# A change to a kernel

A Trainium2 kernel in Tile for eight cores. Each change is traced through the code before it is run; then its result is given, and at the end why.

## The inputs

From the reference program:

~~~python
kernel_name = 'mk_sandwich_d1_jaxref_r4_fd27de'
_drawn_inputs = setup_float32
def setup_float32(seed: int=0):
    np.random.seed(seed)
    _w = jnp.asarray
    def _L0_attn_setup():
        import jax, jax.numpy as jnp
        import numpy as np
        key = jax.random.key(0)
        k1, k2, k3 = jax.random.split(key, 3)
        B, L, D = (8, 1024, 256)
        s = 1.0 / np.sqrt(D)
        return {'x': jax.random.normal(k1, (B, L, D), dtype=jnp.float32), 'Wg': jax.random.normal(k2, (D, D), dtype=jnp.float32) * s, 'bg': jnp.zeros((D,), dtype=jnp.float32), 'Wo': jax.random.normal(k3, (D, D), dtype=jnp.float32) * s, 'bo': jnp.zeros((D,), dtype=jnp.float32)}
    _L0_attn_in = _L0_attn_setup()
    def _L0_ffn_setup():
        import jax, jax.numpy as jnp
        import numpy as np
        E = 8
        C = 320
        D = 256
        H = 1024
        B, S = (4, 512)
        key = jax.random.key(0)
        ks = jax.random.split(key, 12)
        sc = 0.02
        return {'input': jax.random.normal(ks[0], (B, S, D), jnp.float32), 'router_w': jax.random.normal(ks[1], (D, E), jnp.float32) * sc, 'router_b': jnp.zeros((E,), jnp.float32), 'w1': jax.random.normal(ks[2], (E, D, H), jnp.float32) * sc, 'b1': jnp.zeros((E, H), jnp.float32), 'w2': jax.random.normal(ks[3], (E, H, D), jnp.float32) * sc, 'b2': jnp.zeros((E, D), jnp.float32), 'ow1': jax.random.normal(ks[4], (D, H), jnp.float32) * sc, 'ob1': jnp.zeros((H,), jnp.float32), 'ow2': jax.random.normal(ks[5], (H, D), jnp.float32) * sc, 'ob2': jnp.zeros((D,), jnp.float32)}
    _L0_ffn_in = _L0_ffn_setup()
    _d = {'L0_attn_x': _L0_attn_in['x'], 'L0_attn_Wg': _L0_attn_in['Wg'], 'L0_attn_bg': _L0_attn_in['bg'], 'L0_attn_Wo': _L0_attn_in['Wo'], 'L0_attn_bo': _L0_attn_in['bo'], 'L0_ffn_router_w': _L0_ffn_in['router_w'], 'L0_ffn_router_b': _L0_ffn_in['router_b'], 'L0_ffn_w1': _L0_ffn_in['w1'], 'L0_ffn_b1': _L0_ffn_in['b1'], 'L0_ffn_w2': _L0_ffn_in['w2'], 'L0_ffn_b2': _L0_ffn_in['b2'], 'L0_ffn_ow1': _L0_ffn_in['ow1'], 'L0_ffn_ob1': _L0_ffn_in['ob1'], 'L0_ffn_ow2': _L0_ffn_in['ow2'], 'L0_ffn_ob2': _L0_ffn_in['ob2']}
    _x0 = _d['L0_attn_x']
    _d['L0_attn_x'] = jax.random.normal(jax.random.fold_in(jax.random.key(0), 1), (16, 1024, 256), dtype=_x0.dtype)
    del _x0
    return _d
def setup_float32(seed=0):
    import zlib
    import numpy as np
    out = dict(_drawn_inputs(seed))
    spreads = {'L0_attn_bg': (0.0, 0.1),
     'L0_attn_bo': (0.0, 0.1),
     'L0_ffn_router_b': (0.0, 0.1),
     'L0_ffn_b1': (0.0, 0.1),
     'L0_ffn_b2': (0.0, 0.1),
     'L0_ffn_ob1': (0.0, 0.1),
     'L0_ffn_ob2': (0.0, 0.1)}
    factors = {}
    for name, (base, spread) in spreads.items():
        noise = np.random.default_rng([zlib.crc32(name.encode()), seed]).standard_normal(out[name].shape)
        drawn = base * np.exp(spread * noise) if base else spread * noise
        out[name] = jnp.asarray(drawn.astype(out[name].dtype))
    for name, factor in factors.items():
        out[name] = (out[name] * factor).astype(out[name].dtype)
    return out
def setup_inputs():
    return {k: jnp.asarray(v).astype(jnp.bfloat16) for k, v in setup_float32(0).items()}
~~~

## The kernel

This version passes the check below. Parts that the changes do not touch are left out, as marked.

~~~python
import numpy as np
import ml_dtypes
import concourse.bass as bass
import concourse.tile as tile
from concourse import libnrt, mybir
F32 = mybir.dt.float32
BF = mybir.dt.bfloat16
F16 = mybir.dt.float16
I32 = mybir.dt.int32
ALU = mybir.AluOpType
ACTF = mybir.ActivationFunctionType
AX = mybir.AxisListType
# ... lines 13 to 19 left out
D = 256
H = 1024
E = 8
C = 320
NT = 16
NQ = 4
TQ = 4
EPS = 1e-5
# ... lines 28 to 33 stand in the diff
    def __init__(self, ready, slots):
        self.ops, self.ready, self.slots = [], ready, slots
        self.writers, self.where = {}, {}
# ... lines 37 to 102 stand in the diff
                    t_alloc = max(t_alloc, b[0])
                if not ok:
# ... lines 105 to 143 stand in the diff
    return {}
def kernel(tc, ins, outs):
# ... lines 146 to 172 left out
    disp = nc.dram_tensor("disp_buf", [E * C, D], F16)
# ... lines 174 to 176 left out
    with (
        tc.tile_pool(name="const", bufs=1) as cp,
# ... lines 179 to 181 left out
    ):
# ... lines 183 to 204 left out
        brow = cp.tile([128, 776], F16, name="brow")
# ... lines 206 to 225 left out
        e016 = k16[:, 384:512]
        ow1 = cp.tile([128, 2, H], BF, name="ow1")
# ... lines 228 to 230 left out
        w1 = cp.tile([128, 2, H], BF, name="w1")
        w2 = cp.tile([128, 8, D], BF, name="w2")
# ... lines 233 to 246 left out
        epsc = cp.tile([128, 1], F32, name="epsc")
        nc.vector.memset(epsc[:], EPS)
        warm = cp.tile([128, 1], F32, name="warm")
        nc.scalar.activation(warm[:], epsc[:], ACTF.Sigmoid)
        mhalf = cp.tile([128, TQ], F32, name="mhalf")
        nc.vector.memset(mhalf[:], -0.5)
        zer = kp.tile([128, 8], F32, name="zer")
        nc.vector.memset(zer[:], 0.0)
# ... lines 255 to 260 stand in the diff
        wgT = cp.tile([128, 2, D], BF, name="wgT")
        woT = cp.tile([128, 2, D], F16, name="woT")
        bT = cp.tile([128, 18], F32, name="bT")
# ... lines 264 to 268 left out
        junkA = cp.tile([128, D], BF, name="junkA")
# ... lines 270 to 272 left out
        x2 = kp.tile([128, NT, D], F32, name="x2")
        xf = kp.tile([128, 8, D], F16, name="xf")
        xfT = [kp.tile([128, 2, 512], F16, name=f"xfT{q}") for q in range(NQ)]
        oh = kp.tile([128, NT, E], F16, name="oh")
        eix = kp.tile([128, NT], F32, name="eix")
        rkl = kp.tile([128, NT], F32, name="rkl")
        sloti = kp.tile([128, 8], I32, name="sloti")
        st = kp.tile([128, NT, 6], F32, name="st1")
# ... lines 281 to 287 stand in the diff
        aa = [kp.tile([128, 2, 512], F16, name=f"a{q}") for q in range(NQ)]
        bb = [kp.tile([128, 2, 512], F16, name=f"b{q}") for q in range(NQ)]
        xnT_ = [kp.tile([128, 2, 512], F16, name=f"xnT{q}") for q in range(2)]
        xn_ = [kp.tile([128, TQ, D], F16, name=f"xn{k}") for k in range(2)]
        dg_ = [kp.tile([128, TQ, 128], F16, name=f"dg{k}") for k in range(2)]
# ... lines 293 to 301 left out
        ) as cc:
            P = Plan(
                ready=dict(
                    x0=12450, x1=13400, x2=14600, x3=15800, k16=11000, kbf=12700, wgr=13800, wor=15000, bcol=16000,
                    brb=17300, kf=17800, rw=18500, ow2r=20500, ow1=26100, w1=27600, w2=29200, go=11000,
                ),
                slots=dict(ps=8, hO=2, xn=2, xnT=2, dg=2),
# ... lines 309 to 314 stand in the diff
                return banks[P.where[tok]][:].bitcast(dt)
            def copy(e, out, in_):
                if e == "A":
                    nc.scalar.copy(out=out, in_=in_)
                else:
                    nc.vector.tensor_copy(out=out, in_=in_)
            def av(n, a=0, v=0):
                return {"A": 52 + 0.832 * n + a, "V": 100 + 1.04 * n + v}
# ... lines 323 to 331 left out
            G = nc.gpsimd
            T = nc.tensor
            S = nc.scalar
# ... lines 335 to 369 left out
            def f_wo(e, k):
                src = ps16("pto", BF)[:, k * 256 : (k + 1) * 256]
# ... lines 372 to 377 left out
            def center(n, lo, tok):
                v = brb[0:1, lo : lo + D]
                chain(
                    "V",
                    [
                        (335, lambda e: V.bn_stats(out=bst[:, n, :], in_=v)),
                        (75, lambda e: V.bn_aggr(out=bmv[:, n, :], in_=bst[:, n, :])),
                        (
                            200,
                            lambda e: V.tensor_scalar(
                                out=brow[0:1, lo : lo + D], in0=v, scalar1=bmv[0:1, n, 0:1], scalar2=None,
                                op0=ALU.subtract,
                            ),
                        ),
                    ],
# ... lines 393 to 398 stand in the diff
            items = []
            n = 128
            a, b = ow2r[:, :, 0:n], ow2r[:, :, n : 2 * n]
            durs = {128: 2071, 64: 1217, 32: 679, 16: 409, 8: 275, 4: 207, 2: 174, 1: 168}
            while n >= 1:
                dst = tr[:, :, 0:n] if n > 1 else wm[:].unsqueeze(2)
# ... lines 405 to 415 left out
                    lambda e, m=m: (G if e == "P" else V).tensor_tensor(
                        out=ow2[:, m : m + 2, :], in0=ow2r[:, m : m + 2, :],
                        in1=wm[:, m : m + 2].unsqueeze(2).broadcast_to([128, 2, D]), op=ALU.subtract,
                    ),
# ... lines 420 to 432 left out
            def scaled_transpose(name, src_tok, src, dg_tok, dst, w):
                for k in range(2):
                    def f(e, k=k):
                        o = ps(f"{name}{k}")
                        for i in range(TQ):
                            T.matmul(
                                o[:, i * 128 : (i + 1) * 128], lhsT=src()[:, i, k * 128 : (k + 1) * 128],
                                rhs=dg_[P.where[dg_tok]][:, i, :], start=True, stop=True,
                            )
                    op("PE", 330, f, r=[src_tok, dg_tok], w=[f"{name}{k}"], alloc=[("ps", f"{name}{k}")])
                    op(
                        av(512), 0, lambda e, k=k: copy(e, dst()[:, k, :], ps(f"{name}{k}")),
# ... lines 445 to 467 stand in the diff
                    return xnT_[P.where[f"xnT{q}"]]
                if q < 2:
                    for i in range(TQ):
                        j = q * TQ + i
                        op(
# ... lines 473 to 479 left out
                            alloc=[("xn", f"xn{q}")] if not i else [],
                        )
                        op(
# ... lines 483 to 486 left out
                            alloc=[("ps", f"ptx{q}")] if not i else [],
# ... lines 488 to 490 left out
                    for k in range(2):
                        op(
# ... lines 493 to 496 left out
                            alloc=[("xnT", f"xnT{q}")] if not k else [],
                        )
                else:
                    for i in range(TQ):
                        j = q * TQ + i
                        op(
                            {"P": 445, "V": 256}, 0,
                            lambda e, i=i, j=j: (G if e == "P" else V).tensor_scalar(
                                out=xnq()[:, i, :], in0=xs[:, j, :], scalar1=1.0, scalar2=nm3[:, j : j + 1],
                                op0=ALU.mult, op1=ALU.add,
                            ),
                            r=[f"x{q}", f"nm{q}"] + ([f"xnA{q}"] if i else []),
                            w=[f"xn{q}"] + ([f"xnA{q}"] if not i else []),
                            alloc=[("xn", f"xn{q}")] if not i else [],
                        )
                    op("P", 995, lambda e: f_diag(e, f"dgx{q}", rs[:, qs]), r=[f"rs{q}", "k16"], w=[f"dgx{q}"], alloc=[("dg", f"dgx{q}")])
                    for k in range(2):
# ... lines 514 to 520 left out
                        op("PE", 330, f, r=[f"xn{q}", f"dgx{q}"], w=[f"pty{q}{k}"], alloc=[("ps", f"pty{q}{k}")])
                        op(
                            av(512), 0, lambda e, k=k: copy(e, xnT()[:, k, :], ps(f"pty{q}{k}")),
                            r=[f"pty{q}{k}"] + ([f"xnTA{q}"] if k else []),
# ... lines 525 to 530 stand in the diff
                        for k in range(2):
                            T.matmul(
                                ps(f"pg{q}{m}"), lhsT=wgT[:, k, m * 128 : (m + 1) * 128], rhs=xnT()[:, k, :],
                                start=(k == 0), stop=(k == 1),
                            )
                    op("PE", 460, f, r=["wgT", f"xnT{q}"], w=[f"pg{q}{m}"], alloc=[("ps", f"pg{q}{m}")])
# ... lines 537 to 567 stand in the diff
                for m in range(2):
                    init = 0.0 if q % 2 == 0 else hT[q - 1][:, m, 511:512]
                    op(
                        "V", 1160,
                        lambda e, m=m, init=init: V.tensor_tensor_scan(
                            out=hT[q][:, m, :], data0=aa[q][:, m, :], data1=bb[q][:, m, :], initial=init,
                            op0=ALU.mult, op1=ALU.add,
                        ),
# ... lines 576 to 581 stand in the diff
                        for u in range(2):
                            i = i2 * 2 + u
# ... lines 584 to 589 left out
                            T.matmul(o, lhsT=e016, rhs=brow[:, 0:256], start=False, stop=True)
                    op("PE", 720, f, r=[f"hT{q}0", f"hT{q}1", "woT", "brow_bo"], w=[t], alloc=[("ps", t)])
                    for u in range(2):
                        j = q * TQ + i2 * 2 + u
# ... lines 594 to 604 stand in the diff
                            "V", 396,
                            lambda e, u=u, j=j, t=t: V.scalar_tensor_tensor(
                                out=x2[:, j, :], in0=ps(t)[:, u * D : (u + 1) * D], scalar=ss2[:, j : j + 1],
                                in1=xs[:, j, :], op0=ALU.mult, op1=ALU.add,
                            ),
                            r=[t, f"r2{q}{i2}"], w=[f"X{j}"],
                        )
# ... lines 612 to 623 stand in the diff
                            j = q * TQ + i
                            op(
# ... lines 626 to 632 left out
                            op(
# ... lines 634 to 636 left out
                                alloc=[("ps", pt)] if not u else [],
                            )
                        op(
                            av(512), 0,
                            lambda e, i2=i2, pt=pt: copy(
                                e, xfT[q][:, :, i2 * 256 : (i2 + 1) * 256],
                                ps16(pt)[:, 0:512].rearrange("p (k t) -> p k t", k=2),
                            ),
# ... lines 645 to 651 stand in the diff
                        j = q * TQ + i
                        op(
                            {"P": 445, "V": 323}, 0,
                            lambda e, i=i, j=j: (G if e == "P" else V).tensor_scalar(
# ... lines 656 to 660 left out
                            alloc=[("xn", f"xc{q}")] if not i else [],
# ... lines 662 to 688 left out
            def choose(q, pr):
                qs = slice(q * TQ, (q + 1) * TQ)
# ... lines 691 to 714 left out
            def f_eix(e, q):
                qs = slice(q * TQ, (q + 1) * TQ)
# ... lines 717 to 727 left out
            def local_rank(q, pr):
                qs = slice(q * TQ, (q + 1) * TQ)
# ... lines 730 to 738 left out
            def f_scatter(e, j):
                s = G.indirect_dma_start(
                    out=disp[:, :], out_offset=bass.IndirectOffsetOnAxis(ap=sloti[:, j : j + 1], axis=0),
                    in_=xf[:, j, :], in_offset=None, bounds_check=E * C - 1, oob_is_err=False,
                )
                for o in scat:
# ... lines 745 to 750 stand in the diff
                    def f(e, i2=i2):
                        for i in (2 * i2, 2 * i2 + 1):
# ... lines 753 to 757 left out
                chain("V", choose(q, lambda: bank_view(ps(t), 0)), [f"lg{q}", "kf"], [f"oh{q}", t + "x"])
                op("V", 73, lambda e: f_eix(e, q), r=[f"oh{q}"], w=[f"eix{q}"])
                op(
                    "PE", 300 + 300 * (q % 2), lambda e: f_rank(q, bank_view(ps(t), 1)),
# ... lines 762 to 780 left out
                its.append((73, lambda e: V.tensor_tensor(out=sloti[:, qs], in0=sl[:, qs], in1=ov[:, qs], op=ALU.add)))
                chain("V", its, [f"rk{q}", f"eix{q}", f"oh{q}"], [f"slot{q}", f"rkl{q}"])
# ... lines 783 to 788 stand in the diff
            def f_count(pc, half):
                for j in range(8):
                    T.matmul(pc, lhsT=one16, rhs=oh[:, half * 8 + j, :], start=(j == 0), stop=(j == 7))
            def exchange_counts(dst, sem):
                inc = cc.remote_dma_broadcast_einops(dst[:], cnt[0:2, :], remote_sem=sem, repeat="R p c -> S p (R c)")
                cc.wait_inc(sem, inc, acquire=[dst[:]])
            def exchange_tokens(e):
                inc = cc.remote_dma_broadcast_einops(
                    recv[:, :].flatten(), disp[:, :].flatten(), remote_sem=cc.sems[1], rearrange="R (S c) -> S (R c)"
# ... lines 798 to 837 left out
            inv = kp.tile([128, 8], F32, name="inv")
            h1 = kp.tile([128, 8], F32, name="h1")
# ... lines 840 to 845 stand in the diff
                op("P", 400, exchange_tokens, r=["disp", "cntall"], w=["recv"], lat=4000)
                op("PE", 80, lambda e: f_call(cnt_all, ps("pcb")[:, 0:64]), r=["cntall"], w=["pcb"], alloc=[("ps", "pcb")])
# ... lines 848 to 852 left out
                chain(
                    "V",
                    [
# ... lines 856 to 891 left out
                        (
                            73,
                            lambda e: V.tensor_scalar(
                                out=gii[:], in0=gi[:], scalar1=0.0, scalar2=float(E * C - 1), op0=ALU.max, op1=ALU.min
                            ),
                        ),
# ... lines 898 to 903 stand in the diff
                    lambda e: V.tensor_scalar(out=inv[:], in0=grk[:], scalar1=float(C), scalar2=None, op0=ALU.is_ge),
                    r=["grk"], w=["inv"],
# ... lines 906 to 952 left out
            def f_hidden(dst, xT, n, w, m):
                for k in range(2):
                    T.matmul(
                        dst[:, 0:n], lhsT=w[:, k, m * 128 : (m + 1) * 128], rhs=xT[:, k, :], start=(k == 0), stop=(k == 1)
                    )
            def f_relu(e, dst, src, b):
                if e == "A":
                    S.activation(dst, src, ACTF.Relu, bias=b)
# ... lines 961 to 976 stand in the diff
                    )
                    op(
                        {"A": 571, "V": 658}, 0,
# ... lines 980 to 992 stand in the diff
                            r=[f"hO{q}", "ow2", "brow_ob2"] + ([t + "A"] if u else []),
                            w=[t] + ([t + "A"] if not u else []), alloc=[("ps", t)] if not u else [],
                        )
                    for u in range(2):
# ... lines 997 to 1007 stand in the diff
                            "V", 73,
                            lambda e, s2=s2: V.tensor_tensor(out=ss4[:, s2], in0=ss4[:, s2], in1=inv[:, s2], op=ALU.mult),
                            r=[rt, "inv"], w=[rt + "m"],
                        )
                        rt += "m"
                    for u in range(2):
                        j = j0 + u
                        op(
                            "V", 396,
                            lambda e, u=u, j=j, t=t: V.scalar_tensor_tensor(
                                out=ob[:, j, :], in0=ps(t)[:, u * D : (u + 1) * D], scalar=ss4[:, j : j + 1],
                                in1=x2[:, j, :], op0=ALU.mult, op1=ALU.add,
                            ),
# ... lines 1021 to 1035 stand in the diff
                        lambda e, t=t: G.indirect_dma_start(
                            out=xe[:, t, :], out_offset=None, in_=recv[:, :],
                            in_offset=bass.IndirectOffsetOnAxis(ap=gii[:, t : t + 1], axis=0),
                            bounds_check=E * C - 1, oob_is_err=False,
# ... lines 1040 to 1042 left out
                    op(
                        "PE", 140, lambda e, t=t: f_trans(ps16("pte"), xe[:, t, :], t, 384),
                        r=[f"xe{t}"] + (["pteA"] if t else []), w=["pte"] + (["pteA"] if not t else []),
                        alloc=[("ps", "pte")] if not t else [],
# ... lines 1047 to 1078 stand in the diff
                    )
                def f(e):
                    inc = cc.remote_dma_broadcast_einops(
                        yall[:, :].rearrange("p (r f) -> p r f", r=8), yn[:].rearrange("p t d -> p (t d)"),
                        remote_sem=cc.sems[2], repeat="R p f -> S p R f",
                    )
                    cc.wait_inc(cc.sems[2], inc, acquire=[yall[:, :]])
# ... lines 1086 to 1091 stand in the diff
                        lambda e, j=j: G.indirect_dma_start(
                            out=gy[:, j, :], out_offset=None, in_=yrows,
# ... lines 1094 to 1098 left out
                for i in range(4):
                    s2 = slice(2 * i, 2 * i + 2)
                    op(
                        "V", 330,
                        lambda e, s2=s2: V.tensor_tensor(out=ob[:, s2, :], in0=ob[:, s2, :], in1=gy[:, s2, :], op=ALU.add),
                        r=[f"gy{i}", f"ob{2 * i}", f"ob{2 * i + 1}"], w=[f"of{2 * i}", f"of{2 * i + 1}"],
                    )
            def send(j0, n, slot, whole, sem):
                oq = ob[:, j0 : j0 + n, :]
                half, jj = j0 // 8, j0 % 8
                def rows(o):
                    return out[o + 8 * half, :, :].rearrange("(j p) d -> p j d", p=128)[:, jj : jj + n, :]
# ... lines 1111 to 1131 left out
            def f_send(e, k):
                j0, n = PARTS[k]
                send(j0, n, lambda m: recv_o[k][:, m, :, :].rearrange("p t d -> p (t d)"), recv_o[k][:], cc.sems[4 + k])
# ... lines 1135 to 1143 left out
            overflow(1)
            for q in range(2, 4):
# ... lines 1146 to 1151 stand in the diff
                    r=[(f"ob{j}" if j >= 8 else f"of{j}") for j in range(j0, j0 + n)] + ["yall"] * (j0 < 8), w=[f"snd{k}"],
# ... lines 1153 to 1159 stand in the diff
                for o, e in seq:
                    if e == "P":
                        if o["sep"] and o["sep"] == last:
                            G.memset(tick[:], 0.0)
# ... lines 1164 to 1166 left out
            with tc.If(rv != 0):
# ... lines 1168 to 1229 left out
                for q in (2, 3):
                    send(q * TQ, TQ, lambda m, q=q: again[q - 2][m], again[q - 2][:, :, :], cc.sems[4 + NP + q - 2])
~~~

## The check

Each version is built for the chip and then run in the instruction-level simulator with its race detector on. The run must end, and the outputs must be finite and agree with the reference within bounds. A version can fail by a data race, a semaphore race, a deadlock, NaN or inf, wrong values, a read of memory that it has not written, or a refusal by the build. The simulator fills memory that was never written with NaN and refuses most reads of bytes that still belong to an earlier tile. Tile gives a tile its slot at its first write; tiles of one tag take their slots in the order in which the code first writes them, while other ready work may be reordered; a deadlock over slots is found when the kernel is built.

## Change 1, to the kernel above

~~~diff
--- before.py
+++ after.py
@@ -28,6 +28,7 @@
 BIG = 60000.0
 PARTS = [(8, 4), (12, 4), (0, 4), (4, 2), (6, 2)]
 NP = len(PARTS)
+BIAS = {}
 GROUPS = [list(range(8))]
 class Plan:
     SAME = {"PE": 0, "A": 60, "V": 120, "P": 60, "OUT": 0}
@@ -37,66 +38,88 @@
     def op(self, eng, dur, fn, r=(), w=(), alloc=(), lat=0, aset=None, sep=None, p=0):
         alts = eng if isinstance(eng, dict) else {eng: dur}
         o = dict(n=len(self.ops), alts=alts, fn=fn, r=list(r), w=list(w), alloc=list(alloc), lat=lat, aset=aset,
-                 sep=sep, p=p)
+                 sep=sep, p=p, g=self.group)
         self.ops.append(o)
         return o
-    def solve(self):
+    def solve(self, bias=None):
         ops = self.ops
-        writers = {}
-        for o in ops:
-            for t in o["w"]:
-                writers.setdefault(t, []).append(o["n"])
-        users = {}
-        for o in ops:
-            deps = set()
-            for t in o["r"]:
-                assert t in writers or t in self.ready, t
-                deps |= {k for k in writers.get(t, []) if k != o["n"]}
-            o["deps"] = deps
-            o["t0"] = max([self.ready.get(t, 0) for t in o["r"]] + [0])
-            for t in set(o["r"] + o["w"]):
-                users.setdefault(t, []).append(o["n"])
-        succ = {o["n"]: [] for o in ops}
-        for o in ops:
-            for d in o["deps"]:
-                succ[d].append(o["n"])
-        tail = {}
-        def walk(n):
-            if n not in tail:
-                o = ops[n]
-                tail[n] = min(o["alts"].values()) + o["lat"] + 100 + max([walk(s) for s in succ[n]] + [0])
-            return tail[n]
-        for o in ops:
-            walk(o["n"])
+        bias = bias or {}
+        n_ops = len(ops)
+        if not self.built:
+            writers = {}
+            for o in ops:
+                for t in o["w"]:
+                    writers.setdefault(t, []).append(o["n"])
+            self.users = {}
+            for o in ops:
+                deps = set()
+                for t in o["r"]:
+                    assert t in writers or t in self.ready, t
+                    deps |= {k for k in writers.get(t, []) if k != o["n"]}
+                o["deps"] = deps
+                o["t0"] = max([self.ready.get(t, 0) for t in o["r"]] + [0])
+                for t in sorted(set(o["r"] + o["w"])):
+                    self.users.setdefault(t, []).append(o["n"])
+            self.succ = [[] for _ in ops]
+            for o in ops:
+                for d in sorted(o["deps"]):
+                    self.succ[d].append(o["n"])
+            tail = {}
+            def walk(n):
+                if n not in tail:
+                    o = ops[n]
+                    tail[n] = min(o["alts"].values()) + o["lat"] + 100 + max([walk(s) for s in self.succ[n]] + [0])
+                return tail[n]
+            for o in ops:
+                walk(o["n"])
+            self.tail = tail
+            self.built = True
+        succ, users, tail = self.succ, self.users, self.tail
+        prio = [-(tail[n] + ops[n]["p"] + bias.get(ops[n]["g"], 0)) for n in range(n_ops)]
         free = {e: 0.0 for e in self.SAME}
         aset = "sig"
-        slot_free = {tag: [[0.0, None] for _ in range(k)] for tag, k in self.slots.items()}
+        slot_tok = {tag: [None] * k for tag, k in self.slots.items()}
+        slot_at = {tag: [0.0] * k for tag, k in self.slots.items()}
+        left = {t: len(u) for t, u in users.items()}
+        home = {}
+        touch = {}
+        bank_toks = {tok for o in ops for tag, tok in o["alloc"] if tag == "ps"}
+        for o in ops:
+            o["b"] = [t for t in set(o["r"] + o["w"]) if t in bank_toks]
         for tag, tok in self.preset:
-            slot_free[tag][0][1] = tok
+            slot_tok[tag][0] = tok
+            home[tok] = (tag, 0)
             self.where[tok] = 0
         done, start, seq = {}, {}, []
-        todo = set(range(len(ops)))
         eng_of = {}
+        wait = [len(o["deps"]) for o in ops]
+        ready = {}
+        def arm(n):
+            o = ops[n]
+            ready[n] = {}
+            for e in o["alts"]:
+                t = o["t0"]
+                for k in o["deps"]:
+                    t = max(t, done[k] + ops[k]["lat"] + (self.SAME[e] if eng_of[k] == e else 150))
+                ready[n][e] = t
+        for n in range(n_ops):
+            if not wait[n]:
+                arm(n)
         def slot(tag):
             best = None
-            for k, (f, tok) in enumerate(slot_free[tag]):
-                if tok is not None:
-                    if any(u not in done for u in users.get(tok, [])):
-                        continue
-                    f = max(done[u] for u in users[tok]) + 150
-                if best is None or f < best[0]:
-                    best = (f, k)
+            for k, tok in enumerate(slot_tok[tag]):
+                if tok is None and (best is None or slot_at[tag][k] < best[0]):
+                    best = (slot_at[tag][k], k)
             return best
-        while todo:
+        while ready:
             cand = {}
-            for n in todo:
+            slots = {tag: slot(tag) for tag in self.slots}
+            for n, rd in ready.items():
                 o = ops[n]
-                if any(d not in done for d in o["deps"]):
-                    continue
                 t_alloc = 0.0
                 ok = True
                 for tag, tok in o["alloc"]:
-                    b = slot(tag)
+                    b = slots[tag]
                     if b is None:
                         ok = False
                         break
@@ -105,39 +128,57 @@
                     continue
                 best = None
                 for e, d in o["alts"].items():
-                    rdy = max(o["t0"], t_alloc)
-                    for k in o["deps"]:
-                        rdy = max(rdy, done[k] + ops[k]["lat"] + (self.SAME[e] if eng_of[k] == e else 150))
-                    s = max(rdy, free[e])
-                    dd = d
+                    s = max(rd[e], t_alloc, free[e])
+                    for t in o["b"]:
+                        for e2, at in touch.get(t, ()).items() if t in touch else ():
+                            if e2 != e:
+                                s = max(s, at + 130)
                     if e == "A" and o["aset"] and o["aset"] != aset:
-                        dd += 1283
-                    if best is None or s + dd < best[0]:
-                        best = (s + dd, s, e, dd)
-                cand.setdefault(best[2], []).append((best[1], -(tail[n] + o["p"]), n, best[3]))
-            assert cand, [(n, ops[n]["r"], ops[n]["w"]) for n in sorted(todo)][:10]
+                        d += 1283
+                    c = s + d + (self.pen if e != "P" and "P" in o["alts"] else 0)
+                    if best is None or c < best[0]:
+                        best = (c, s, e, d)
+                cand.setdefault(best[2], []).append((best[1], prio[n], n, best[3]))
+            assert cand, [(n, ops[n]["r"], ops[n]["w"]) for n in sorted(ready)][:10]
             pick = None
             for e, c in cand.items():
                 m = min(x[0] for x in c)
-                x = min((y for y in c if y[0] <= m + self.slack), key=lambda y: (y[1], y[0]))
+                x = min((y for y in c if y[0] <= m + self.slack), key=lambda y: (y[1], y[0], y[2]))
                 if pick is None or x[0] < pick[1][0]:
                     pick = (e, x)
             e, (s, _, n, dd) = pick
             o = ops[n]
             for tag, tok in o["alloc"]:
-                _, k = slot(tag)
-                slot_free[tag][k][1] = tok
+                k = slots[tag][1]
+                slot_tok[tag][k] = tok
+                home[tok] = (tag, k)
                 self.where[tok] = k
             if e == "A" and o["aset"]:
                 aset = o["aset"]
             start[n], done[n], eng_of[n] = s, s + dd, e
             free[e] = s + dd
-            todo.discard(n)
+            for t in o["b"]:
+                touch.setdefault(t, {})[e] = s + dd
+            del ready[n]
             seq.append((s, len(seq), n, e))
+            for t in set(o["r"] + o["w"]):
+                left[t] -= 1
+                if not left[t] and t in home:
+                    tag, k = home[t]
+                    slot_tok[tag][k] = None
+                    slot_at[tag][k] = max(done[u] for u in users[t]) + 150
+            for k in succ[n]:
+                wait[k] -= 1
+                if not wait[k]:
+                    arm(k)
+        assert len(done) == n_ops
         self.span = max(done[o["n"]] + o["lat"] for o in ops)
         self.start, self.done, self.eng_of = start, done, eng_of
         seq.sort()
         return [(ops[n], e) for _, _, n, e in seq]
+    built = False
+    pen = 1500
+    group = ""
     slack = 60
     preset = ()
 def input_shard_spec():
@@ -255,6 +296,8 @@
         gy = kp.tile([128, 8, D], BF, name="gy")
         nc.gpsimd.memset(gy[:], 0.0)
         tick = kp.tile([1, 1], F32, name="tick")
+        yn = kp.tile([128, 3, D], BF, name="yn")
+        nc.gpsimd.memset(yn[:, 2, :], 0.0)
         banks = [pp_.tile([128, 512], F32, name=f"bank{k}") for k in range(8)]
         for n in range(9):
             nc.tensor.matmul(banks[n % 8][:], lhsT=id16, rhs=k16[:], start=True, stop=True)
@@ -281,7 +324,7 @@
         mv = kp.tile([128, NT, 2], F32, name="mv1")
         rs = kp.tile([128, NT], F32, name="rs1")
         nm3 = kp.tile([128, NT], F32, name="nm3")
-        nmr = kp.tile([128, 8], F32, name="nmr")
+        nm16 = kp.tile([128, NT], F32, name="nm16")
         ss2 = kp.tile([128, NT], F32, name="ss2")
         ss3 = kp.tile([128, NT], F32, name="ss3")
         ss4 = kp.tile([128, NT], F32, name="ss4")
@@ -309,6 +352,7 @@
             )
             P.preset = [("hO", "ow2r")]
             op = P.op
+            P.group = "w"
             def ps(tok):
                 return banks[P.where[tok]][:]
             def ps16(tok, dt=F16):
@@ -393,6 +437,7 @@
                     ["brb"], [tok],
                 )
             center(0, 0, "brow_bo")
+            P.group = "w2"
             center(1, 256, "brow_ob2")
             op("P", 150, lambda e: G.tensor_copy(out=brow[0:1, 768:776], in_=brb[0:1, 768:776]), r=["brb"], w=["brow_r"])
             op("P", 567, lambda e: G.tensor_copy(out=brow[0:1, 512:768], in_=brb[0:1, 512:768]), r=["brb"], w=["brow_b2"])
@@ -445,23 +490,30 @@
                         r=[f"{name}{k}"] + w, w=[w[0]],
                     )
             def gate(q):
+                P.group = f"st{q}"
                 qs = slice(q * TQ, (q + 1) * TQ)
                 for j in range(q * TQ, (q + 1) * TQ):
                     op("V", 420, lambda e, j=j: f_stats(e, j), r=[f"x{q}"], w=[f"mv{q}"])
                 op(
-                    "V", 73,
-                    lambda e: V.tensor_scalar(out=rs[:, qs], in0=mv[:, qs, 1], scalar1=EPS, scalar2=None, op0=ALU.add),
-                    r=[f"mv{q}"], w=[f"ve{q}"],
-                )
-                op(
-                    "P", 983, lambda e: G.tensor_tensor(out=rs[:, qs], in0=rs[:, qs], in1=mhalf[:], op=ALU.pow),
-                    r=[f"ve{q}"], w=[f"rs{q}"],
+                    "P", 983,
+                    lambda e: G.scalar_tensor_tensor(
+                        out=rs[:, qs], in0=mv[:, qs, 1], scalar=EPS, in1=mhalf[:], op0=ALU.add, op1=ALU.pow
+                    ),
+                    r=[f"mv{q}"], w=[f"rs{q}"],
                 )
                 op(
                     "V", 73,
                     lambda e: V.tensor_scalar(out=nm3[:, qs], in0=mv[:, qs, 0], scalar1=-1.0, scalar2=None, op0=ALU.mult),
                     r=[f"mv{q}"], w=[f"nm{q}"],
                 )
+                op(
+                    "V", 73,
+                    lambda e: V.tensor_scalar(
+                        out=nm16[:, qs], in0=mv[:, qs, 0], scalar1=-1.0 / 16, scalar2=None, op0=ALU.mult
+                    ),
+                    r=[f"mv{q}"], w=[f"nk{q}"],
+                )
+                P.group = f"xn{q}"
                 def xnq():
                     return xn_[P.where[f"xn{q}"]]
                 def xnT():
@@ -525,6 +577,7 @@
                             w=[f"xnT{q}"] + ([f"xnTA{q}"] if not k else []),
                             alloc=[("xnT", f"xnT{q}")] if not k else [],
                         )
+                P.group = f"g{q}"
                 g = bb[q]
                 for m in range(2):
                     def f(e, m=m):
@@ -537,31 +590,32 @@
                     op(
                         "A", 575,
                         lambda e, m=m: S.activation(g[:, m, :], ps(f"pg{q}{m}"), ACTF.Sigmoid, bias=bT[:, m : m + 1]),
-                        r=[f"pg{q}{m}", "bT"] + (["sqA"] if q >= LATE else []), w=[f"g{q}{m}", "sig" if q >= LATE else "sig0"], aset="sig",
-                    )
-                    op(
-                        "V" if q < 2 else {"V": 202, "P": 600}, 202,
+                        r=[f"pg{q}{m}", "bT"], w=[f"g{q}{m}"],
+                    )
+                    op(
+                        {"V": 202, "P": 600}, 0,
                         lambda e, m=m: (V if e == "V" else G).tensor_scalar(
                             out=aa[q][:, m, :], in0=g[:, m, :], scalar1=-1.0, scalar2=1.0, op0=ALU.mult, op1=ALU.add
                         ),
                         r=[f"g{q}{m}"], w=[f"a{q}{m}"],
                     )
                     op(
-                        "V" if q < 2 else {"V": 335, "P": 980}, 335,
+                        {"V": 335, "P": 1050}, 0,
                         lambda e, m=m: (V if e == "V" else G).tensor_tensor(
                             out=g[:, m, :], in0=g[:, m, :], in1=xnT()[:, m, :], op=ALU.mult
                         ),
                         r=[f"g{q}{m}", f"a{q}{m}", f"xnT{q}"], w=[f"b{q}{m}"],
                     )
-            SQ0, SQ1 = ["sig0"], ["sig0", "sig"]
-            LATE = 2
-            def rstd(name, dst, scale, r, w, first, wsq=()):
+            def rstd(name, dst, r, w, n, np_=128):
                 op(
-                    "A", 190, lambda e: S.activation(dst, dst, ACTF.Sqrt, bias=epsc[:], scale=scale),
-                    r=list(r) + (SQ0 if first else SQ1), w=[f"q_{name}"] + list(wsq), aset="sqrt",
-                )
-                op("V", 85, lambda e: V.reciprocal(out=dst, in_=dst), r=[f"q_{name}"], w=[w])
+                    "P", 170 + 205 * n,
+                    lambda e: G.scalar_tensor_tensor(
+                        out=dst, in0=dst, scalar=EPS, in1=mhalf[0:np_, 0:n], op0=ALU.add, op1=ALU.pow
+                    ),
+                    r=r, w=[w],
+                )
             def attn_tail(q):
+                P.group = f"sc{q}"
                 qs = slice(q * TQ, (q + 1) * TQ)
                 first = q < 2
                 hT = bb
@@ -576,6 +630,7 @@
                         r=[f"a{q}{m}", f"b{q}{m}"] + ([f"hT{q - 1}{m}"] if q % 2 else []), w=[f"hT{q}{m}"],
                     )
                 for i2 in range(2):
+                    P.group = f"A{q}"
                     t = f"pa{q}{i2}"
                     s2 = slice(q * TQ + i2 * 2, q * TQ + i2 * 2 + 2)
                     def f(e, i2=i2, t=t):
@@ -594,11 +649,12 @@
                         op(
                             "A", 357,
                             lambda e, u=u, j=j, t=t: S.activation(
-                                junkA[:], ps(t)[:, u * D : (u + 1) * D], ACTF.Square, accum_out=ss2[:, j : j + 1]
+                                junkA[:], ps(t)[:, u * D : (u + 1) * D], ACTF.Square, scale=1.0 / 16,
+                                accum_out=ss2[:, j : j + 1],
                             ),
                             r=[t], w=[f"ss{q}{i2}"],
                         )
-                    rstd(f"r2{q}{i2}", ss2[:, s2], 1.0 / D, [f"ss{q}{i2}"], f"r2{q}{i2}", first, ["sqA"] if first else [])
+                    rstd(f"r2{q}{i2}", ss2[:, s2], [f"ss{q}{i2}"], f"r2{q}{i2}", 2)
                     for u in range(2):
                         j = q * TQ + i2 * 2 + u
                         op(
@@ -612,12 +668,14 @@
                         op(
                             "A", 493,
                             lambda e, j=j: S.activation(
-                                junkA[:], x2[:, j, :], ACTF.Square, bias=nm3[:, j : j + 1], accum_out=ss3[:, j : j + 1]
-                            ),
-                            r=[f"X{j}", f"nm{q}"], w=[f"s3{q}{i2}" if first else f"s3{q}"],
-                        )
+                                junkA[:], x2[:, j, :], ACTF.Square, bias=nm16[:, j : j + 1], scale=1.0 / 16,
+                                accum_out=ss3[:, j : j + 1],
+                            ),
+                            r=[f"X{j}", f"nk{q}"], w=[f"s3{q}{i2}" if first else f"s3{q}"],
+                        )
+                    P.group = f"B{q}"
                     if first:
-                        rstd(f"r3{q}{i2}", ss3[:, s2], 1.0 / D, [f"s3{q}{i2}"], f"r3{q}{i2}", first, ["sqA"])
+                        rstd(f"r3{q}{i2}", ss3[:, s2], [f"s3{q}{i2}"], f"r3{q}{i2}", 2)
                         pt = f"ptf{q}{i2}"
                         for u in range(2):
                             i = i2 * 2 + u
@@ -645,7 +703,7 @@
                             r=[pt], w=[f"xfT{q}", f"xfT{q}{i2}"],
                         )
                 if not first:
-                    rstd(f"r3{q}", ss3[:, qs], 1.0 / D, [f"s3{q}"], f"r3{q}", first)
+                    rstd(f"r3{q}", ss3[:, qs], [f"s3{q}"], f"r3{q}", 4)
                     def xc():
                         return xn_[P.where[f"xc{q}"]]
                     for i in range(TQ):
@@ -745,6 +803,7 @@
                     tc.declare_no_dep(s.ins, o.ins, reason="slots are unique")
                 scat.append(s)
             def route(q):
+                P.group = f"rt{q}"
                 qs = slice(q * TQ, (q + 1) * TQ)
                 t = f"pr{q}"
                 for i2 in range(2):
@@ -783,6 +842,7 @@
                 P.ops[-1]["w"].append(t + "end")
                 for o_ in P.ops[-5:-3]:
                     o_["r"].append(t)
+                P.group = f"sca{q}"
                 for j in range(q * TQ, (q + 1) * TQ):
                     op("P", 1020, lambda e, j=j: f_scatter(e, j), r=[f"slot{q}", f"xf{j}"], w=["disp"], lat=2000, sep="scatter")
             cnt = kp.tile([128, 8], F16, name="cnt")
@@ -840,6 +900,7 @@
             h2 = kp.tile([128, 8], F32, name="h2")
             yi = kp.tile([128, 8], I32, name="yi")
             def dispatch():
+                P.group = "disp"
                 op("PE", 560, lambda e: f_count(ps("pc")[:, 0:8], 0), r=["oh0", "oh1"], w=["pc"], alloc=[("ps", "pc")])
                 op("V", 73, lambda e: V.tensor_copy(out=cnt[:], in_=ps("pc")[:, 0:8]), r=["pc"], w=["cnt"])
                 op("P", 400, lambda e: exchange_counts(cnt_all, cc.sems[0]), r=["cnt"], w=["cntall"], lat=2500)
@@ -898,6 +959,7 @@
                     ],
                     ["call", "kf"], ["gii"],
                 )
+                P.group = "own"
                 chain("V", [(135, f_off1), (135, lambda e: f_off2(e, off0[:]))] + global_rank(0, off0[:]), ["call", "kf", "oh0", "oh1", "rkl0", "rkl1"], ["grk"])
                 op(
                     "V", 73,
@@ -961,16 +1023,18 @@
                 else:
                     V.tensor_scalar(out=dst, in0=src, scalar1=b, scalar2=0.0, op0=ALU.add, op1=ALU.max)
             def f_second(dst, h, i, w, b):
+                n = dst.shape[0]
                 for m in range(8):
-                    T.matmul(dst, lhsT=h[:, m, i * 128 : (i + 1) * 128], rhs=w[:, m, :], start=(m == 0), stop=False)
-                T.matmul(dst, lhsT=e016, rhs=b, start=False, stop=True)
+                    T.matmul(dst, lhsT=h[:, m, i * 128 : i * 128 + n], rhs=w[:, m, :], start=(m == 0), stop=False)
+                T.matmul(dst, lhsT=e016[:, 0:n], rhs=b, start=False, stop=True)
             def overflow(q):
+                P.group = f"D{q}"
                 def hO():
                     return hO_[P.where[f"hO{q}"]]
                 for m in range(8):
                     t = f"ph{q}{m}"
                     op(
-                        "PE", 490, lambda e, m=m, t=t: f_hidden(ps(t), xfT[q], 512, ow1, m),
+                        "PE", 530, lambda e, m=m, t=t: f_hidden(ps(t), xfT[q], 512, ow1, m),
                         r=[f"xfT{q}", "ow1", "bT"] + ([f"hOA{q}"] if m else []),
                         w=[t] + ([f"hOA{q}"] if not m else []),
                         alloc=[("ps", t)] + ([("hO", f"hO{q}")] if not m else []),
@@ -980,13 +1044,14 @@
                         lambda e, m=m, t=t: f_relu(e, hO()[:, m, :], ps(t), bT[:, 2 + m : 3 + m]),
                         r=[t], w=[f"hO{q}"],
                     )
+                P.group = f"F{q}"
                 for i2 in range(2):
                     t = f"pf{q}{i2}"
                     j0 = q * TQ + i2 * 2
                     s2 = slice(j0, j0 + 2)
                     for u in range(2):
                         op(
-                            "PE", 1130,
+                            "PE", 1185,
                             lambda e, u=u, i2=i2, t=t: f_second(
                                 ps(t)[:, u * D : (u + 1) * D], hO(), i2 * 2 + u, ow2, brow[:, 256:512]
                             ),
@@ -997,11 +1062,12 @@
                         op(
                             "A", 357,
                             lambda e, u=u, t=t, j0=j0: S.activation(
-                                junkA[:], ps(t)[:, u * D : (u + 1) * D], ACTF.Square, accum_out=ss4[:, j0 + u : j0 + u + 1]
+                                junkA[:], ps(t)[:, u * D : (u + 1) * D], ACTF.Square, scale=1.0 / 16,
+                                accum_out=ss4[:, j0 + u : j0 + u + 1],
                             ),
                             r=[t], w=[f"s4{q}{i2}"],
                         )
-                    rstd(f"r4{q}{i2}", ss4[:, s2], 1.0 / D, [f"s4{q}{i2}"], f"r4{q}{i2}", False)
+                    rstd(f"r4{q}{i2}", ss4[:, s2], [f"s4{q}{i2}"], f"r4{q}{i2}", 2)
                     rt = f"r4{q}{i2}"
                     if q < 2:
                         op(
@@ -1021,15 +1087,19 @@
                             r=[t, rt, f"X{j}"], w=[f"ob{j}"],
                         )
             xe = kp.tile([128, 3, D], F16, name="xe")
-            xeT = kp.tile([128, 2, 384], F16, name="xeT")
-            hE = kp.tile([128, 8, 384], BF, name="hE")
-            yn = kp.tile([128, 3, D], BF, name="yn")
+            xeT = kp.tile([128, 2, C], F16, name="xeT")
+            hE = kp.tile([128, 8, C], BF, name="hE")
             ste = kp.tile([128, 3, 6], F32, name="ste3")
             mve = kp.tile([128, 3, 2], F32, name="mve3")
+            def rows(t):
+                return min(128, C - 128 * t)
+            def pe(t):
+                return ps(f"pe{t}")[0 : rows(t), 0:D]
             def f_estats(e, t):
-                V.bn_stats(out=ste[:, t, :], in_=ps(f"pe{t}")[:, 0:D])
-                V.bn_aggr(out=mve[:, t, :], in_=ste[:, t, :])
+                V.bn_stats(out=ste[0 : rows(t), t, :], in_=pe(t))
+                V.bn_aggr(out=mve[0 : rows(t), t, :], in_=ste[0 : rows(t), t, :])
             def own_expert():
+                P.group = "X"
                 for t in range(3):
                     op(
                         "P", 957,
@@ -1047,32 +1117,33 @@
                     )
                 for k in range(2):
                     op(
-                        av(384), 0,
-                        lambda e, k=k: copy(e, xeT[:, k, :], ps16("pte")[:, k * 384 : (k + 1) * 384]),
+                        av(C), 0,
+                        lambda e, k=k: copy(e, xeT[:, k, :], ps16("pte")[:, k * 384 : k * 384 + C]),
                         r=["pte"], w=["xeT"],
                     )
                 for m in range(8):
                     t = f"pq{m}"
                     op(
-                        "PE", 380, lambda e, m=m, t=t: f_hidden(ps(t), xeT, 384, w1, m), r=["xeT", "w1"], w=[t],
+                        "PE", 340, lambda e, m=m, t=t: f_hidden(ps(t), xeT, C, w1, m), r=["xeT", "w1"], w=[t],
                         alloc=[("ps", t)],
                     )
                     op(
-                        {"A": 464, "V": 525}, 0,
-                        lambda e, m=m, t=t: f_relu(e, hE[:, m, :], ps(t)[:, 0:384], bT[:, 10 + m : 11 + m]),
+                        {"A": 411, "V": 458}, 0,
+                        lambda e, m=m, t=t: f_relu(e, hE[:, m, :], ps(t)[:, 0:C], bT[:, 10 + m : 11 + m]),
                         r=[t], w=["hE"],
                     )
                 for t in range(3):
                     op(
-                        "PE", 1130, lambda e, t=t: f_second(ps(f"pe{t}")[:, 0:D], hE, t, w2, brow[:, 512:768]),
+                        "PE", 1185, lambda e, t=t: f_second(pe(t), hE, t, w2, brow[:, 512:768]),
                         r=["hE", "w2", "brow_b2"], w=[f"pe{t}"], alloc=[("ps", f"pe{t}")],
                     )
                     op("V", 520, lambda e, t=t: f_estats(e, t), r=[f"pe{t}"], w=[f"mve{t}"])
-                    rstd(f"rse{t}", mve[:, t, 1:2], 1.0, [f"mve{t}"], f"rse{t}", False)
+                    rstd(f"rse{t}", mve[0 : rows(t), t, 1:2], [f"mve{t}"], f"rse{t}", 1, rows(t))
                     op(
                         "V", 452,
                         lambda e, t=t: V.tensor_scalar(
-                            out=yn[:, t, :], in0=ps(f"pe{t}")[:, 0:D], scalar1=mve[:, t, 0:1], scalar2=mve[:, t, 1:2],
+                            out=yn[0 : rows(t), t, :], in0=pe(t), scalar1=mve[0 : rows(t), t, 0:1],
+                            scalar2=mve[0 : rows(t), t, 1:2],
                             op0=ALU.subtract, op1=ALU.mult,
                         ),
                         r=[f"pe{t}", f"rse{t}"], w=["yn"],
@@ -1086,6 +1157,7 @@
                 op("P", 400, f, r=["yn", "recv"], w=["yall"], lat=5000)
             yrows = yall[:, :].rearrange("p (r d) -> (p r) d", d=D)
             def combine():
+                P.group = "comb"
                 for j in range(8):
                     op(
                         "P", 957,
@@ -1146,6 +1218,7 @@
                 gate(q)
                 attn_tail(q)
                 overflow(q)
+            P.group = "send"
             for k, (j0, n) in enumerate(PARTS):
                 op(
                     "P", 400, lambda e, k=k: f_send(e, k),
@@ -1153,7 +1226,7 @@
                     lat=5500,
                 )
                 op("OUT", n * 8 * 182, lambda e: None, r=[f"snd{k}"], w=[f"out{k}"])
-            seq = P.solve()
+            seq = P.solve(BIAS)
             print("predicted", P.span)
             with tc.manual_schedule():
                 last = None
~~~

### Trace

1. Hunks in order.
 - `BIAS = {}` is added. `Plan.op` stores `g`. `Plan.solve` is rewritten with incremental slots, `touch`, `pen` and cached graphs.
 - `yn` moves up and `yn[:, 2, :]` is zeroed on gpsimd.
 - `nmr` goes and `nm16 [128, 16]` comes.
 - `gate`: one Pool `scalar_tensor_tensor` writes `rs`, a new op writes `nm16` (token `nk{q}`), and the `a`/`b` ops may run on Pool for every q.
 - `aset` is dropped on the Sigmoid, and `sig`, `sig0`, `sqA` and `LATE` go.
 - `rstd` becomes one Pool op, add then pow, on `ss2`, `ss3`, `ss4` and `mve`.
 - The Squares gain `scale=1.0 / 16`.
 - Own expert: `xeT` and `hE` shrink from 384 to 320 columns, with `rows(t)`, `pe(t)` and a row count `n` in `f_second`.
 - `P.group` labels, changed durations, and `P.solve(BIAS)`.

2. Planner dependencies. `wait[n] = len(o["deps"])`, and `succ[d]` holds n once per dep, so each scheduling of a dep lowers `wait` by one and `arm(n)` runs at zero. `arm` uses `done[k] + lat + SAME or 150`, the same formula as the removed loop. A start is thus never before a producer's end, and `seq.sort()` on `(s, len(seq))` keeps producers ahead. `built`, `pen` and `group` are class attributes, present before the first use. The closing `assert len(done) == n_ops` would catch a lost op.

3. Planner slots. Can a bank be handed out while still in use? `left[t] = len(users[t])`, and each op is entered in `users` once per distinct token. The decrement runs over `set(o["r"] + o["w"])`, also once. At zero, `slot_tok` becomes None and `slot_at = max(done) + 150`. The next owner has `s = max(rd[e], t_alloc, free[e])`, so it is emitted after every old user. The preset `ow2r` gets `home[tok] = (tag, 0)`, so hO slot 0 is released too. An op that takes two slots, `("ps", t)` and `("hO", ...)`, uses two tags, so one `slots` snapshot suffices. `touch` only pushes starts later. Closed by the `left` count.

4. Could the greedy choice exhaust slots and hit `assert cand`? A `pa` bank waits on Square, `rstd` and the x2 op, none of which takes a bank. A `ph` bank waits on relu, `pg` on the Sigmoid, `pe` on stats, `rstd` and the `yn` op. For `xn`/`dg`, `xc2` comes only after x2 of q=2, hence after `xn2` and `dgx2` are finished. A dg pair of `dgx3` and another token with two blocked xn slots would need `xc3` before `xn3`, which the data forbids. hO slot 0 is freed by the `ow2` weight chain, which takes no hO. No cycle is found in the printed ops.

5. `gate`: Pool computes `(mv[:, qs, 1] + EPS) pow mhalf`, which is 1/sqrt(var+eps), the value that the removed pair gave. Operands are SBUF `mv`, `mhalf [128,4]` and `rs`; no PSUM is involved, which the Trainium skill forbids to GpSimd on its PSUM page. Is the instruction itself legal on Pool? The passing code already issues a two-tensor `pow` there, and a float scalar with two SBUF tensors adds no memory. The Trainium skill does not say which fused forms Pool accepts, so a small refusal risk remains.

6. `nm16` is written as -mean/16 under `nk{q}`. The Square reads `bias=nm16[:, j : j + 1]` with `r=[f"X{j}", f"nk{q}"]`. The Trainium skill's ScalarE page gives `func(scale * in + bias)`, so each term is ((x-mean)/16)², and 256 terms sum to the mean square, D = 256. The later `1.0 / D` is gone from `rstd`, so the scale is applied exactly once. The name `nm3` stays written under `nm{q}` for its printed reader in the q >= 2 path.

7. `ss2` and `ss4` have no bias: sum of (x/16)² equals sum x²/256. The removed Sqrt used `scale=1.0/D` plus eps, then reciprocal; the new op gives (ms + EPS)^-0.5, equal. All Squares feeding `rstd` (ss2, ss3, ss4) got the scale. The expert's call used scale 1.0 on a `bn_aggr` variance, and there is no Square there. Consistent.

8. `rstd` shapes. `n=2` gives `ss2[:, s2]` against `mhalf[0:128, 0:2]`; `n=4` for `ss3[:, qs]` uses all 4 columns of `mhalf`; `n=1, np_=64` gives `mve[0:64, 2, 1:2]` against `mhalf[0:64, 0:1]`. All start at partition 0. The in-place write has the same element order in and out. Readers wait on token `r2`, `r3`, `r4` or `rse`, which `w=[w]` still supplies; in `overflow` the `inv` multiply reads `rt` and writes `rt + "m"` afterwards.

9. Removed `sqA`, `sig0`, `sig`: these ordered only table switches. The printed readers (`LATE`, SQ0, SQ1) go with them. With Sqrt out of these ops, no switch needs grouping. No data passed through those tokens.

10. `a`/`b` on Pool for q < 2. `b` reads `g`, `a{q}{m}` and `xnT`, and overwrites `g` in place. The `a` op read `g` first and `b` has `f"a{q}{m}"` in `r`, so the write-after-read is ordered in emission and Tile makes the semaphore. Operands `aa`, `bb` and `xnT_` are F16 SBUF tiles.

11. Expert rows: `rows(0)=128, rows(1)=128, rows(2)=min(128, 64)=64`. `xeT` copies `ps16("pte")[:, k*384 : k*384+320]`: for k=1 that is 384..703, inside the transposed 768 columns. `f_hidden` with n=320 writes `dst[:, 0:320]` from `xT[:, k, :]`, 320 wide. Relu fills `hE[:, m, 0:320]`.

12. `f_second` at t=2: `h[:, m, 256 : 256 + 64]` ends at 320, the edge of `hE`. The bias matmul uses `e016[:, 0:64]` and `brow[:, 512:768]`, both F16, giving [64, 256] into `pe(2)`. The first matmul has start=True, and per the Trainium skill's PSUM page that clears the bank's `has_written` bits (not its data) over quadrants 0 and 1, exactly the two that the chain writes. For t=0 n=128, as before; in `overflow`, dst is 128 rows, so `i*128 : i*128+128` is unchanged. Stats and the `yn` op read only `[0:64]`, so no unwritten PSUM is read.

13. Does the broadcast then read unwritten `yn`? `yn[:].rearrange("p t d -> p (t d)")` sends all 128 rows × 768. Slices 0 and 1 are written in full; slice 2 rows 64..127 now come only from `nc.gpsimd.memset(yn[:, 2, :], 0.0)`. That precedes the planned ops, and the later write of rows 0..63 is ordered against it by Tile. Slots 320..383 lie beyond C, so their zeros carry no routed token.

14. Names: `rows` in kernel scope is shadowed only locally by `def rows(o)` in `send`, and `pe` clashes with no printed function. Space: `xeT` and `hE` shrink, `yn` only moves, `nm16` adds 32 bytes over `nmr`. The fallback under `tc.If(rv != 0)` is left out; its use of these names cannot be read.

15. Exchanges: the counts, token, yall and send ops keep their `r` tokens and semaphores; only positions on the Pool queue may move. All cores run the same emitted order, and each wait sits in the same function as its broadcast, so no core waits in another order.

16. Weighing: no certain fault was found. The riskiest new access is the full `yn` broadcast after only 64 rows of slice 2 are computed, closed by the memset of `yn[:, 2, :]`. Second is the fused Pool add-pow, whose acceptance is unproved but whose operands are sound. The forecast is a pass.

Verdict before the run: it passes the check (chance of passing: 80 in 100).

### Result

The version was refused by the build.

~~~text
ValueError: I-290: Engine Pool is invalid for TensorScalarPtr instruction. Must be DVE. A scalar_tensor_tensor runs only on the Vector engine (DVE), and the compiler refuses the program. Use nc.vector.scalar_tensor_tensor
~~~

## Trying a fix

Step 5 left open whether Pool accepts the fused form; the message (I-290) answers that `scalar_tensor_tensor` runs only on DVE. It does not say which call was met. The change adds two on `G`: the op of `gate` that writes `rs[:, qs]`, and the op of `rstd` that writes `dst`, used for `ss2`, `ss3`, `ss4` and `mve`. Both are fixed to "P", so every path issues the refused instruction; the other printed calls of that form are on `V`. A repair that keeps this work on Pool has to supply (x + EPS) pow -0.5 in forms that Pool takes. The passing kernel ran `G.tensor_tensor` with `ALU.pow` and `G.tensor_scalar`. Splitting the fused call into those two inside one planned op keeps the work on Pool and the Sqrt away.

~~~diff
--- before.py
+++ after.py
@@ -490,4 +490,7 @@
                         r=[f"{name}{k}"] + w, w=[w[0]],
                     )
+            def f_rsqrt(dst, src, mh):
+                G.tensor_scalar(out=dst, in0=src, scalar1=1.0, scalar2=EPS, op0=ALU.mult, op1=ALU.add)
+                G.tensor_tensor(out=dst, in0=dst, in1=mh, op=ALU.pow)
             def gate(q):
                 P.group = f"st{q}"
@@ -496,8 +499,6 @@
                     op("V", 420, lambda e, j=j: f_stats(e, j), r=[f"x{q}"], w=[f"mv{q}"])
                 op(
-                    "P", 983,
-                    lambda e: G.scalar_tensor_tensor(
-                        out=rs[:, qs], in0=mv[:, qs, 1], scalar=EPS, in1=mhalf[:], op0=ALU.add, op1=ALU.pow
-                    ),
+                    "P", 1133,
+                    lambda e: f_rsqrt(rs[:, qs], mv[:, qs, 1], mhalf[:]),
                     r=[f"mv{q}"], w=[f"rs{q}"],
                 )
@@ -609,8 +610,6 @@
             def rstd(name, dst, r, w, n, np_=128):
                 op(
-                    "P", 170 + 205 * n,
-                    lambda e: G.scalar_tensor_tensor(
-                        out=dst, in0=dst, scalar=EPS, in1=mhalf[0:np_, 0:n], op0=ALU.add, op1=ALU.pow
-                    ),
+                    "P", 320 + 205 * n,
+                    lambda e: f_rsqrt(dst, dst, mhalf[0:np_, 0:n]),
                     r=r, w=[w],
                 )
~~~

No printed `scalar_tensor_tensor` stays on Pool. The two replacement calls use forms that the passing code issues there, on the same partitions, and Tile orders the write of `dst` before its read. No tile or token is added. The planned durations grow by 150, so the plan's order may move, with no slot cycle known. The refusal may have hidden another fault, such as a left-out use of `nmr` or a bound in the 320-column path; a pass remains more likely. Chance of passing: 77 in 100.

The patched version passed the check.

The run confirms that the program builds and passes the check once both fused calls are gone; the patched version was not run on a chip. It cures the fault and adds no token between ops. It gives up the fusion: each planned op now issues two Pool instructions, an add and a `pow`. The multiply by 1.0 changes no value. The 150 added to each duration was not tested alone. No other printed call needs mending.

## Why change 1 failed

The deciding rule comes from the build's message: `scalar_tensor_tensor` is an instruction of the Vector engine alone, whatever memory its operands lie in. Before the change, `gate` did its add on `V` and its `pow` through `G.tensor_tensor`, `rstd` used a Sqrt on `S` and `V.reciprocal`, and the printed calls of the fused form were all on `V`. Both new ops list only `"P"` and call `G`, so every plan issues it on Pool.

On a chip. The build refuses this version, so no program exists and nothing reaches a chip.

The trace in hindsight. Step 5 went wrong. It says "a float scalar with two SBUF tensors adds no memory" and leaves "a small refusal risk". It inferred legality of the fused form from a different instruction, `G.tensor_tensor` with `pow`, and from operand placement. Step 8 checked shapes, element order and tokens for the same instruction in `rstd` but not its engine, and step 16 ranked the risk second.

The printed kernel gave a signal. The earlier sites offering both engines, `(G if e == "P" else V)`, use `tensor_scalar` or `tensor_tensor`, while each printed `scalar_tensor_tensor` before the change is `V.scalar_tensor_tensor` under a plain `"V"`. That is evidence, not the rule.

Step 9 holds: `sig0`, `sig` and `sqA` carried no data, and its ground is that Sqrt has left these ops. Step 4's slot argument was a sketch; the patched version keeps that planner and its list of ops, with longer durations for the `pow` ops, and it built.

To carry over. When a change fuses operations into one instruction on Pool, whichever engines ran them before, check that the fused instruction itself is allowed there: legality of `tensor_scalar` and `tensor_tensor` on Pool says nothing about `scalar_tensor_tensor`, which the build accepts only on the Vector engine.
